# A change to a kernel

A Trainium2 kernel in raw Bass. Each change is traced through the code before it is run; then its result is given, and at the end why.

## The inputs

The reference program's inputs, by name, type and shape:

~~~text
x: float32 [16, 100, 128]
ctx_768: float32 [16, 1444, 96]
L0_attn_wq: float32 [128, 128]
L0_attn_wk: float32 [128, 128]
L0_attn_wv: float32 [128, 128]
L0_xattn_Wq: float32 [128, 1024]
L0_xattn_Wk: float32 [96, 1024]
L0_xattn_Wv: float32 [96, 1024]
L0_xattn_Wo: float32 [1024, 128]
L0_xattn_bo: float32 [128]
L0_ffn_ternary_weight: int32 [128, 128]
L0_ffn_bias: float32 [128]
L0_ffn_act_scale: float32 []
~~~

## The kernel

This version passes the check below. Parts that the changes do not touch are left out, as marked.

~~~python
from contextlib import ExitStack
import concourse.bass as bass
from concourse import mybir
COPIES = [(0, 36, "hi"), (0, 28, "lo"), (0, 36, "hi"), (28, 8, "lo")]
LOW_AT = 64
def decoder_layer(nc, x_in, ctx_in, ctx_last_in, ctxT_in, wself_in, wqT_in, wkT_in, wvT_in, wo_in, bo_in,
                  tern_in, fbias_in, ascale_in, cos_in, sin_in, last_in, out):
    F32, F32R, I32 = mybir.dt.float32, mybir.dt.float32r, mybir.dt.int32
    ALU, ACT, AX = mybir.AluOpType, mybir.ActivationFunctionType, mybir.AxisListType
    B, S, D = x_in.shape
    NK, DC = ctx_in.shape[1:]
    DH, H, _ = wqT_in.shape
    T = B * S
    P = nc.NUM_PARTITIONS
    Q = H * S
    NCH = -(-NK // P)
    FULL = NK // P
    REST = NK - FULL * P
    ROWS = sum(keys for _, keys, _ in COPIES)
    NT = FULL * P + ROWS
    BLK = 4 * S
    PAIR = 2 * BLK
    NB = Q // BLK
    BSTEPS = NCH // 2
    STEPS = NB * BSTEPS
    FILLS = 3
    LAG = 2
    RING = 3
    QT = -(-Q // P)
    FIRST = -(-PAIR // P)
    PIECES = 3
    PW = 482
    PAT = [0, PW, NK - PW]
    QB = H // 4
    PARTS = 4
    EPS = 1e-5
    MAGIC = 1.5 * 2.0 ** 23
    QMAX = 127.0
    FLT_MAX = 3.4028234663852886e38
    LOOPED = B - 4
    assert NCH % 2 == 0 and STEPS % RING == 0 and STEPS % 2 == 0 and Q % PAIR == 0 and BLK <= 512
    assert sum(keys for _, keys, kind in COPIES if kind == "lo") == REST and ROWS <= P
    assert LOW_AT == sum(keys for _, keys, _ in COPIES[:2]) and COPIES[0][1] == COPIES[2][1] == REST
    with ExitStack() as stack:
        def sb(name, shape, dt=F32):
            return stack.enter_context(nc.sbuf_tensor(name, shape, dt))
        def two(name, shape, dt=F32):
            return [sb(f"{name}{i}", shape, dt) for i in range(2)]
        def sem(name):
            return stack.enter_context(nc.semaphore(name))
        X = sb("X", [S, B, D])
        M = sb("M", [D, H, DC])
        G = sb("G", [DC, H, D])
        wqT = sb("wqT", [DH, H, D])
        wkT = sb("wkT", [DH, H, DC])
        wvT = sb("wvT", [DH, H, DC])
        wo = sb("wo", [DH, H, D])
        ident = sb("ident", [P, P])
# ... lines 59 to 68 left out
        minus_half = sb("minus_half", [S, 1])
        q_hi = two("q_hi", [DC + 1, Q], F32R)
        q_lo = two("q_lo", [DC, Q], F32R)
        cT_hi = two("cT_hi", [DC + 1, NCH * P], F32R)
        cT_lo = two("cT_lo", [DC, NCH * P], F32R)
        cN_hi = two("cN_hi", [P, NCH, DC + 2], F32R)
        cN_lo = two("cN_lo", [P, FULL, DC], F32R)
# ... lines 76 to 84 left out
        sums = sb("sums", [H, S])
        rsums = sb("rsums", [H, S])
        o_sb = two("o_sb", [DC + 1, Q])
        rrow = sb("rrow", [1, Q])
        rball = sb("rball", [DC, Q])
        st1, st2, st3 = (sb(f"st{i}", [S, 6]) for i in (1, 2, 3))
        mv1, mv2, mv3 = (sb(f"mv{i}", [S, 2]) for i in (1, 2, 3))
        ve1, ve2, ve3 = (sb(f"ve{i}", [S, 1]) for i in (1, 2, 3))
# ... lines 93 to 98 left out
        V = two("V", [S, D])
# ... lines 100 to 108 left out
        x2T = two("x2T", [D, S])
# ... lines 110 to 115 left out
        banks = stack.enter_context(nc.psum_tensor("banks", [P, 8, 512], F32))
        ST, OUT, MISC, SIDE = 0, 4, 6, 5
# ... lines 118 to 127 left out
        rrow_in_s = sem("rrow_in_s")
        out_s = sem("out_s")
        const_s = sem("const_s")
        mg_ready = sem("mg_ready")
        st_ready = sem("st_ready")
        pv_done = sem("pv_done")
        misc_ready = sem("misc_ready")
        max0_ready = sem("max0_ready")
        m_done, g_done = sem("m_done"), sem("g_done")
        hi_done, exp_done = sem("hi_done"), sem("exp_done")
        o_evac = sem("o_evac")
        qhi_done = sem("qhi_done")
# ... lines 140 to 143 left out
        misc_free = sem("misc_free")
# ... lines 145 to 152 left out
        pchain = sem("pchain")
        cTlo_done, cNlo_done, on_done = sem("cTlo_done"), sem("cNlo_done"), sem("on_done")
        rstd_done = [sem(f"rstd{i}_done") for i in (1, 2, 3)]
        x1b_done, x2b_done = sem("x1b_done"), sem("x2b_done")
        def at_least(eng, s, value):
            if not isinstance(value, int) or value > 0:
                eng.wait_ge(s, value)
        SELF = ("T1", "QK", "V", "S", "PT", "AO", "T2")
        START = [("T1", 0), ("T1", 1), ("QK", 0), ("V", 0), ("QK", 1), ("V", 1), ("S", 0), ("S", 1),
                 ("PT", 0), ("PT", 1), ("AO", 0), ("T2", 0)] + [("q", j) for j in range(QB)] + [
                 ("AO", 1), ("T2", 1), ("negmax_a", 0)]
        NSTART = len(START)
        INPUT = {"QK": ("T1",), "V": ("T1",), "AO": ("PT",), "q": ("T2",), "F": ("T3",)}
        GBANKS = [OUT, SIDE, MISC, MISC + 1]
        RINGED = [SIDE, MISC + 1, MISC]
        BETWEEN = {0: ("q", 2), 1: ("q", 3), 2: ("AO", 1), 4: ("T2", 1)}
        MAXES = [0, 2, 1, 1, 1, 2, 2, 3, 2, 3, 2, 2, 1, 4, 2, 1, 2, 1, 2, 2, 3]
        MAX_END = len(MAXES)
        AT = {s: [] for s in range(STEPS)}
        for what, s in zip(SELF[:-1], (3, 4, 5, 6, 8, 12)):
# ... lines 173 to 179 left out
        AT[MAX_END].append(("negmax", 0, 1))
        for what, s in (("T3", 19), ("F", 20)):
            AT[s].append((what, 0, -1))
        LATE = ("q", "y")
        for j in range(QB):
            AT[(0, 3, 5, 8)[j]].append(("q", j, 1))
        AT[12].append(("y", 0, -1))
        AT[15].append(("T2", 0, 2))
        for s, what, j in ((10, "sums", 0), (11, "yh", 0), (16, "sums", 1), (17, "yh", 1), (21, "sums", 2),
                           (22, "yh", 2)):
# ... lines 190 to 196 left out
        TAIL = [("sums", 3), ("yh", 3), ("T3", 0), ("F", 0)]
        def present(b, away, what=None):
            if away == 0:
                return isinstance(b, int) and b == (0 if what in BATCH_0 else B - 1)
            return not isinstance(b, int) or 0 <= b + away < B
        def length(b):
            return sum(present(b, away, what) for items in AT.values() for what, _, away in items)
        FULLBODY = sum(away != 0 for items in AT.values() for _, _, away in items)
        assert FULLBODY % FILLS == 0
        def base(b):
            if isinstance(b, int):
                return NSTART + sum(length(i) for i in range(b))
            return NSTART + length(0) - FULLBODY + b * FULLBODY
        def ring_bank(use):
            return RINGED[(use - NSTART) % FILLS]
        def body_uses(b):
            k, found = 0, []
            parity = base(b if isinstance(b, int) else 1)
            for items in AT.values():
                found.append([])
                for what, j, away in items:
                    if present(b, away, what):
                        found[-1].append((what, j, away, base(b) + k, ring_bank(parity + k)))
                        k += 1
            return found
        def use_of(b, wanted):
            return next(use for step in body_uses(b) for what, _, _, use, _ in step if what == wanted)
        def batches(eng, body):
            body(0, 0)
            with eng.Fori(0, LOOPED // 2) as i:
                for h in (0, 1):
                    body(i * 2 + (1 + h), 1 - h)
            for b in range(LOOPED + 1, B):
                body(b, b % 2)
        def chunk(s, i):
            return (2 * (s % BSTEPS) + i + FULL) % NCH
        def qtile(t):
            return min(t * P, Q - P)
        class Order:
            def __init__(self, eng, s, each):
                self.eng, self.s, self.each = eng, s, each
                self.count = 0
                self.at = 0
                self.looped = False
# ... lines 241 to 255 left out
            def mark(self, ins):
                ins.then_inc(self.s, 1)
                self.at += 1
            def wait(self):
                self.eng.wait_ge(self.s, self.base + self.at)
            def link(self, ins):
                self.mark(ins)
                self.wait()
        @block.sync
        def _(sp):
# ... lines 266 to 271 left out
            def load_ctx(n):
                sp.dma_start(cT_raw[:, :], ctxT_in[n, :, :]).then_inc(ctx_in_s, 16)
                sp.dma_start(cN_raw[:, 0:FULL, :],
                             ctx_in[n, 0:FULL * P, :].rearrange("(p j) d -> p j d", j=FULL)).then_inc(ctx_in_s, 16)
                sp.dma_start(cN_raw[0:ROWS, FULL, :], ctx_last_in[n, :, :]).then_inc(ctx_in_s, 16)
# ... lines 277 to 284 left out
            def split_done(n):
                sp.wait_ge(cThi_done, 2 * (n + 1))
                sp.wait_ge(cNhi_done, n + 1)
                sp.wait_ge(cTlo_done, n + 1)
                sp.wait_ge(cNlo_done, n + 1)
                sp.wait_ge(last_done, n + 1)
            def move_negmax(n, par, use, first=0):
                sp.wait_ge(misc_free, use + 1)
                full = Q // P
                sp.dma_start(q_hi[par][DC:DC + 1, first * P:full * P].bitcast(F32),
                             negmaxT[0:full - first, :].bitcast(F32)).then_inc(row_in_s, 16)
                sp.dma_start(q_hi[par][DC:DC + 1, full * P:Q].bitcast(F32),
                             negmaxT[full - first:QT - first, P - (Q - full * P):P].bitcast(F32)).then_inc(row_in_s, 16)
            def move_sums(n, par):
                sp.wait_ge(o_evac, NB * (n + 1))
                sp.dma_start(sums[:, :], o_sb[par][DC:DC + 1, :].rearrange("p (h s) -> p h s", h=H)).then_inc(sums_in_s, 16)
                sp.wait_ge(recip_done, n + 1)
                sp.dma_start(rrow[:, :].rearrange("p (h s) -> p h s", h=H), rsums[:, :]).then_inc(rrow_in_s, 16)
            def store(n, par, use):
                sp.wait_ge(misc_free, use + 1)
                sp.dma_start(out[n, :, :], result[par][:, :]).then_inc(out_s, 16)
            split_done(0)
            load_ctx(1)
            sp.wait_ge(misc_free, NSTART)
            sp.dma_start(q_hi[0][DC:DC + 1, 0:FIRST * P].bitcast(F32),
                         negmaxT[0:FIRST, :].bitcast(F32)).then_inc(row_a_in_s, 16)
            def body(b, par):
                ahead = b + 2 if isinstance(b, int) else sp.snap(b + 2)
                before = b - 1 if isinstance(b, int) else sp.snap(b - 1)
                if present(b, 0, "negmax_b"):
                    move_negmax(0, 0, use_of(0, "negmax_b"), FIRST)
                if present(b, -1):
                    move_sums(b - 1, 1 - par)
                if present(b, 2):
                    split_done(b + 1)
                    load_ctx(ahead)
                if present(b, -1):
                    store(before, 1 - par, use_of(b, "F"))
                if present(b, 1):
                    move_negmax(b + 1, 1 - par, use_of(b, "negmax"))
# ... lines 325 to 327 left out
        NCONST = 4 + 2 * 6
        @block.gpsimd
        def _(pool):
            nc.gpsimd.memset(ident[:, :], 0.0).then_inc(pchain, 1)
            nc.gpsimd.memset(mask[:, :], 0.0).then_inc(pchain, 1)
            pool.wait_ge(pchain, 2)
            nc.gpsimd.affine_select(out=ident[:, :], in_=ident[:, :], compare_op=ALU.not_equal, fill=1.0,
# ... lines 335 to 339 left out
            made = [4]
            pool.wait_ge(const_s, 4)
            def constant(view, value):
                nc.gpsimd.memset(view.bitcast(F32), value).then_inc(const_s, 1)
                made[0] += 1
                pool.wait_ge(const_s, made[0])
            def padding(i):
                constant(cT_hi[i][:, NT:NCH * P], 0.0)
                constant(cT_lo[i][:, NT:NCH * P], 0.0)
                constant(cN_hi[i][:, FULL, :], 0.0)
                constant(cT_hi[i][DC:DC + 1, 0:NT], 1.0)
                constant(cN_hi[i][:, 0:FULL, DC:DC + 2], 1.0)
                pool.wait_ge(last_in_s, 16)
                nc.gpsimd.tensor_copy(cN_hi[i][:, FULL, DC:DC + 1], last[:, 1:2]).then_inc(const_s, 1)
                made[0] += 1
                pool.wait_ge(const_s, made[0])
            order = Order(pool, pchain, 4)
            order.count = 2
            order.base = 2
            def power(i, n, ve, mv, rs):
                pool.wait_ge(stats_done[i], n + 1)
                order.link(nc.gpsimd.tensor_tensor(out=ve[:, :], in0=mv[:, 1:2], in1=eps[:, :], op=ALU.add))
                nc.gpsimd.tensor_tensor(out=rs[:, :], in0=ve[:, :], in1=minus_half[:, :],
                                        op=ALU.pow).then_inc(rstd_done[i], 1)
            def residual(n, par):
                nc.gpsimd.tensor_tensor(out=X[:, bass.ds(n, 1), :].rearrange("p a d -> p (a d)"), in0=x1[par][:, :], in1=bo_bc[:, :],
                                        op=ALU.add).then_inc(x1b_done, 1)
            def split_T(n, par, rows_in=0):
                pool.wait_ge(cThi_done, 2 * (n + 1))
                at_least(pool, st_ready, (n - 1) * STEPS)
                half = NT // 2
                nc.gpsimd.tensor_tensor(out=cT_lo[par][:, 0:half], in0=cT_raw[:, 0:half],
                                        in1=cT_hi[par][0:DC, 0:half].bitcast(F32), op=ALU.subtract)
                at_least(pool, rrow_in_s, rows_in * 16)
                nc.gpsimd.tensor_tensor(out=cT_lo[par][:, half:NT], in0=cT_raw[:, half:NT],
                                        in1=cT_hi[par][0:DC, half:NT].bitcast(F32), op=ALU.subtract).then_inc(cTlo_done, 1)
            def split_N(n, par):
                pool.wait_ge(cNhi_done, n + 1)
                at_least(pool, pv_done, (n - 1) * STEPS)
                nc.gpsimd.tensor_tensor(out=cN_lo[par][:, :, :], in0=cN_raw[:, 0:FULL, :],
                                        in1=cN_hi[par][:, 0:FULL, 0:DC].bitcast(F32), op=ALU.subtract).then_inc(cNlo_done, 1)
            def normalize(n, par):
                if isinstance(n, int):
                    pool.wait_ge(rrow_in_s, (n + 1) * 16)
                order.link(nc.gpsimd.partition_broadcast(rball[:, :], rrow[:, :]))
                nc.gpsimd.tensor_tensor(out=o_sb[par][0:DC, :], in0=o_sb[par][0:DC, :], in1=rball[:, :],
                                        op=ALU.mult).then_inc(on_done, 1)
            def ffn_input(n):
                power(2, n, ve3, mv3, rs3)
                nc.gpsimd.tensor_tensor(out=x2b[:, :], in0=x2[:, :], in1=fb_bc[:, :], op=ALU.add).then_inc(x2b_done, 1)
            for n in (0, 1):
                power(0, n, ve1, mv1, rs1)
            padding(0)
            pool.wait_ge(ffn_in_s, 16 * 4)
            power(1, 0, ve2, mv2, rs2)
            residual(0, 0)
# ... lines 396 to 400 left out
            def body(b, par):
                order.enter(b)
                if present(b, 2):
                    power(0, b + 2, ve1, mv1, rs1)
                if present(b, 1):
                    split_T(b + 1, 1 - par, b if present(b, -1) else 0)
                if present(b, -1):
                    normalize(b - 1, 1 - par)
                if present(b, 1):
                    split_N(b + 1, 1 - par)
                if present(b, 2):
                    power(1, b + 2, ve2, mv2, rs2)
                    residual(b + 2, par)
                if present(b, -1):
                    ffn_input(b - 1)
# ... lines 416 to 419 left out
        def _(act):
            def self_exp(n, par):
                act.wait_ge(smax_done, n + 1)
                nc.scalar.activation(sc[par][:, :], sc[par][:, :], ACT.Exp, bias=nsmax[par][:, :],
                                     accum_out=ssum[par][:, :]).then_inc(sexp_done, 1)
            def high_N(n, par, part):
                if part == 0:
                    act.wait_ge(ctx_in_s, (n + 1) * 48)
                    at_least(act, pv_done, (n - 1) * STEPS)
                if part < PARTS - 1:
                    chunks = slice(part * FULL // (PARTS - 1), (part + 1) * FULL // (PARTS - 1))
                    nc.scalar.activation(cN_hi[par][:, chunks, 0:DC], cN_raw[:, chunks, :], ACT.Copy)
                else:
                    nc.scalar.activation(last_hi[:, :], cN_raw[0:ROWS, FULL, :], ACT.Copy).then_inc(cNhi_done, 1)
            def high_q(n, par, j, use, bank):
                act.wait_ge(misc_ready, use + 1)
                nc.scalar.activation(q_hi[par][0:DC, j * BLK:(j + 1) * BLK], banks[0:DC, bank, 0:BLK],
                                     ACT.Copy).then_inc(qhi_done, 1)
            def evacuate(n, par, blk):
                act.wait_ge(pv_done, n * STEPS + (blk + 1) * BSTEPS)
                nc.scalar.activation(o_sb[par][:, blk * BLK:(blk + 1) * BLK], banks[0:DC + 1, OUT, 0:BLK],
                                     ACT.Copy).then_inc(o_evac, 1)
            def g_bank(j):
                act.wait_ge(mg_ready, 5 + j)
                nc.scalar.activation(G[:, 4 * j:4 * j + 4, :],
                                     banks[0:DC, GBANKS[j], :].rearrange("p (h d) -> p h d", h=4),
                                     ACT.Copy).then_inc(g_done, 1)
            for j in range(4):
                if 1 <= j <= 2:
                    self_exp(j - 1, j - 1)
                act.wait_ge(mg_ready, j + 1)
                nc.scalar.activation(M[:, 4 * j:4 * j + 4, :],
                                     banks[:, j, 0:4 * DC].rearrange("p (h d) -> p h d", h=4),
                                     ACT.Copy).then_inc(m_done, 1)
            act.wait_ge(const_s, NCONST // 2 + 2)
            for j in range(QB):
                k = START.index(("q", j))
                high_q(0, 0, j, k, MISC + k % 2)
                if j < 2:
# ... lines 459 to 462 left out
            g_bank(3)
            act.wait_ge(const_s, NCONST)
            def body(b, par):
                at = body_uses(b)
                for s in range(STEPS):
                    n = b * STEPS + s
                    pair = banks[:, ST + 2 * (s % 2):ST + 2 * (s % 2) + 2, 0:BLK]
                    act.wait_ge(st_ready, n + 1)
                    at_least(act, pv_done, n - RING + 1)
                    nc.scalar.activation(pr_hi[:, s % RING, :].rearrange("p (a q) -> p a q", a=2), pair, ACT.Exp,
                                         scale=float(DH) ** -0.5).then_inc(hi_done, 1)
                    nc.scalar.activation(pair, pair, ACT.Exp, scale=float(DH) ** -0.5).then_inc(exp_done, 1)
                    if s == LAG - 1 and present(b, -1):
                        evacuate(b - 1, 1 - par, NB - 1)
                    if s > LAG and s % BSTEPS == LAG - 1:
                        evacuate(b, par, s // BSTEPS - 1)
                    for what, j, away, use, bank in at[s]:
                        if what == "q":
                            high_q(b + 1, 1 - par, j, use, bank)
                    if present(b, 1) and 3 <= s < 3 + PARTS:
                        high_N(b + 1, 1 - par, s - 3)
                    if s == 6 and present(b, 2):
                        self_exp(b + 2, par)
# ... lines 486 to 488 left out
        def _(dve):
# ... lines 490 to 492 left out
            def stats(st, x):
                order.mark(nc.vector.bn_stats(st[:, :], x))
            def aggregate(i, st, mv):
                nc.vector.bn_aggr(mv[:, :], st[:, :]).then_inc(stats_done[i], 1)
            def normalized(i, n, dst, x, mv, rs, done):
                dve.wait_ge(rstd_done[i], n + 1)
                return nc.vector.tensor_scalar(dst, x, mv[:, 0:1], rs[:, :], ALU.subtract, ALU.mult).then_inc(done, 1)
            def row(n):
                return X[:, bass.ds(n, 1), :].rearrange("p a d -> p (a d)")
            def consume(n, par, what, j, use, bank):
                dve.wait_ge(misc_ready, use + 1)
                here = banks[:, bank, :]
                if what == "q":
                    dve.wait_ge(qhi_done, n * QB + j + 1)
                    nc.vector.tensor_tensor(q_lo[par][:, j * BLK:(j + 1) * BLK], here[0:DC, 0:BLK],
                                            q_hi[par][0:DC, j * BLK:(j + 1) * BLK].bitcast(F32),
                                            ALU.subtract).then_inc(misc_free, 1)
                elif what == "max":
                    t, p = divmod(j, PIECES)
# ... lines 512 to 558 left out
                elif what == "AO":
                    order.wait()
                    nc.vector.scalar_tensor_tensor(out=x1[par][:, :], in0=here[0:S, 0:D], scalar=rsum[par][:, :],
                                                   in1=row(n), op0=ALU.mult, op1=ALU.add).then_inc(misc_free, 1)
                    dve.wait_ge(misc_free, use + 1)
                    stats(st2, x1[par][:, :])
                elif what == "T2":
                    nc.vector.tensor_copy(x2T[par][:, :], here[:, 0:S]).then_inc(misc_free, 1)
                elif what == "y":
                    dve.wait_ge(x1b_done, n + 1)
                    nc.vector.tensor_tensor(x2[:, :], here[0:S, 0:D], row(n), ALU.add).then_inc(misc_free, 1)
                    dve.wait_ge(misc_free, use + 1)
                    stats(st3, x2[:, :])
# ... lines 572 to 593 left out
            def quantize(part):
                if part == 0:
                    order.wait()
                    link(nc.vector.tensor_scalar(xneg[:, :], xq[:, :], scl[:, 3:4], 0.0, ALU.mult, ALU.min))
                    link(nc.vector.tensor_scalar(xq[:, :], xq[:, :], scl[:, 3:4], 0.0, ALU.mult, ALU.max))
                elif part == 1:
                    link(nc.vector.scalar_tensor_tensor(out=xq[:, :], in0=xq[:, :], scalar=QMAX, in1=xneg[:, :],
                                                        op0=ALU.min, op1=ALU.add))
                    link(nc.vector.tensor_scalar(xq[:, :], xq[:, :], -QMAX, MAGIC, ALU.max, ALU.add))
                else:
                    nc.vector.tensor_scalar(xq[:, :], xq[:, :], MAGIC, scl[:, 2:3], ALU.subtract,
                                            ALU.mult).then_inc(xd_done, 1)
            def high_T(n, par, half):
                if half == 0:
                    dve.wait_ge(ctx_in_s, (n + 1) * 48)
                    at_least(dve, st_ready, (n - 1) * STEPS)
                keys = slice(half * NT // 2, (half + 1) * NT // 2)
                nc.vector.tensor_copy(cT_hi[par][0:DC, keys], cT_raw[:, keys]).then_inc(cThi_done, 1)
            def last_chunk(n, par):
                dve.wait_ge(cNhi_done, n + 1)
                nc.vector.scalar_tensor_tensor(out=cN_hi[par][0:ROWS, FULL, 0:DC], in0=last_hi[:, :].bitcast(F32),
                                               scalar=last[0:ROWS, 0:1], in1=cN_raw[0:ROWS, FULL, :],
                                               op0=ALU.mult, op1=ALU.add).then_inc(last_done, 1)
            def normalize3(n):
                dve.wait_ge(rstd_done[2], n + 1)
                order.mark(nc.vector.tensor_scalar(xq[:, :], x2[:, :], mv3[:, 0:1], rs3[:, :], ALU.subtract, ALU.mult))
            def start(what, n):
                k = START.index((what, n))
                if what == "q":
                    consume(0, 0, what, n, k, MISC + k % 2)
                else:
                    consume(n, n, what, 0, k, MISC + k % 2)
# ... lines 626 to 677 left out
            def body(b, par):
                at = body_uses(b)
                order.enter(b)
                for s in range(STEPS):
                    n = b * STEPS + s
                    whats = [what for what, *_ in at[s]]
                    if s == 0 and present(b, 1):
                        high_T(b + 1, 1 - par, 0)
                        high_T(b + 1, 1 - par, 1)
                    if present(b, 2):
                        if s == 0:
                            stats(st1, row(b + 2))
                        if s == 2:
                            normalized(0, b + 2, xn1[par][:, :], row(b + 2), mv1, rs1, xn1_done)
                        if s == 13:
                            normalized(1, b + 2, xn2[par][:, :], x1[par][:, :], mv2, rs2, xn2_done)
                    if present(b, -1):
                        if s == 15:
                            normalize3(b - 1)
                        if 16 <= s <= 18:
                            quantize(s - 16)
                    for what, j, away, use, bank in at[s]:
                        if what not in LATE:
                            consume(b + away, par if away % 2 == 0 else 1 - par, what, j, use, bank)
                    y_before = s > 0 and "y" in [what for what, *_ in at[s - 1]]
                    if s == 0 or "AO" in whats or y_before:
                        order.wait()
                    dve.wait_ge(exp_done, n + 1)
                    dve.wait_ge(hi_done, n + 1)
                    at_least(dve, pv_done, n - RING + 1)
                    slot = ST + 2 * (s % 2)
                    if s % BSTEPS == 0:
                        rows = slice(LOW_AT, LOW_AT + REST)
                        nc.vector.tensor_tensor(pr_hi[rows, s % RING, 0:BLK], banks[rows, slot, 0:BLK],
                                                pr_hi[rows, s % RING, 0:BLK].bitcast(F32), ALU.subtract)
                        nc.vector.tensor_tensor(pr_lo[:, s % RING, BLK:PAIR], banks[:, slot + 1, 0:BLK],
                                                pr_hi[:, s % RING, BLK:PAIR].bitcast(F32),
                                                ALU.subtract).then_inc(lo_done, 1)
                    else:
                        nc.vector.tensor_tensor(pr_lo[:, s % RING, :].rearrange("p (a q) -> p a q", a=2),
                                                banks[:, slot:slot + 2, 0:BLK],
                                                pr_hi[:, s % RING, :].bitcast(F32).rearrange("p (a q) -> p a q", a=2),
                                                ALU.subtract).then_inc(lo_done, 1)
                    if s == 10 and present(b, 1):
                        last_chunk(b + 1, 1 - par)
                    if s == 0 and present(b, 2):
                        aggregate(0, st1, mv1)
                    if "AO" in whats:
                        aggregate(1, st2, mv2)
                    if y_before:
                        aggregate(2, st3, mv3)
                    if s == 3 and present(b, -1):
                        dve.wait_ge(sums_in_s, b * 16)
                        nc.vector.reciprocal(rsums[:, :], sums[:, :]).then_inc(recip_done, 1)
                    for what, j, away, use, bank in at[s]:
                        if what in LATE:
                            consume(b + away, par if away % 2 == 0 else 1 - par, what, j, use, bank)
            batches(dve, body)
            order.enter(B)
            for k, (what, j) in enumerate(TAIL):
                if what == "T3":
                    order.wait()
                    aggregate(2, st3, mv3)
                    normalize3(B - 1)
# ... lines 742 to 745 left out
        def _(pe):
            def fill(n, par, what, j, use, bank, behind, ring=FILLS):
# ... lines 748 to 751 left out
                    at_least(pe, misc_free, use - ring + 1)
                here = banks[:, bank, :]
                if what == "q":
                    for i in range(4):
                        h = 4 * j + i
                        mm = nc.tensor.matmul(here[0:DC, i * S:(i + 1) * S], M[:, h, :], x2T[par][:, :],
                                              start=True, stop=True)
                elif what == "max":
                    t, p = divmod(j, PIECES)
                    if j == 0:
                        pe.wait_ge(cThi_done, 2 * (n + 1))
                    bank_of = [(qtile(i) + P - 1) // BLK for i in range(QT)]
                    if p == 0 and (t == 0 or bank_of[t] > bank_of[t - 1]):
                        pe.wait_ge(qhi_done, n * QB + bank_of[t] + 1)
                    mm = nc.tensor.matmul(here[:, 0:PW], q_hi[par][0:DC, qtile(t):qtile(t) + P],
                                          cT_hi[par][0:DC, PAT[p]:PAT[p] + PW], start=True, stop=True)
                elif what == "max_b":
                    t, p = divmod(j, PIECES)
                    mm = nc.tensor.matmul(here[:, 0:PW], q_hi[par][0:DC, qtile(t):qtile(t) + P],
                                          cT_hi[par][0:DC, PAT[p]:PAT[p] + PW], start=True, stop=True)
                elif what == "negmax_a":
                    pe.wait_ge(negmax_a_done, 1)
# ... lines 774 to 799 left out
                    mm = nc.tensor.transpose(here[:, 0:S], xn2[par][:, :], ident[0:S, 0:S])
                elif what == "y":
                    pe.wait_ge(on_done, n + 1)
                    for h in range(H):
                        mm = nc.tensor.matmul(here[0:S, 0:D], o_sb[par][0:DC, h * S:(h + 1) * S], G[:, h, :],
                                              start=(h == 0), stop=(h == H - 1))
                elif what == "sums":
                    pe.wait_ge(o_evac, n * NB + j + 1)
                    for i in range(4):
# ... lines 809 to 824 left out
            def start(what, n):
                k = START.index((what, n))
                behind = [START[k - 1][0]] if k else []
                if what == "q":
                    fill(0, 0, what, n, k, MISC + k % 2, behind, 2)
                else:
                    fill(n, n, what, 0, k, MISC + k % 2, behind, 2)
            def m_bank(j):
                for i in range(4):
                    mm = nc.tensor.matmul(banks[:, j, i * DC:(i + 1) * DC], wqT[:, 4 * j + i, :],
                                          wkT[:, 4 * j + i, :], start=True, stop=True)
                mm.then_inc(mg_ready, 1)
            def g_bank(j):
                if j == 0:
                    pe.wait_ge(wvo_in_s, 32)
                if j == 2:
                    pe.wait_ge(misc_free, NSTART - 1)
                for i in range(4):
                    mm = nc.tensor.matmul(banks[0:DC, GBANKS[j], i * D:(i + 1) * D], wvT[:, 4 * j + i, :],
                                          wo[:, 4 * j + i, :], start=True, stop=True)
                mm.then_inc(mg_ready, 1)
# ... lines 846 to 863 left out
            start("q", 1)
            pe.wait_ge(cThi_done, 2)
            for t in range(FIRST):
                pe.wait_ge(qhi_done, (qtile(t) + P - 1) // BLK + 1)
                at_least(pe, max0_done, t - 1)
                for p in range(PIECES):
                    mm = nc.tensor.matmul(banks[:, PIECES * (t % 2) + p, 0:PW], q_hi[0][0:DC, qtile(t):qtile(t) + P],
                                          cT_hi[0][0:DC, PAT[p]:PAT[p] + PW], start=True, stop=True)
                mm.then_inc(max0_ready, 1)
                if t == 0:
                    g_bank(1)
                    pe.wait_ge(g_done, 2)
                if t in BETWEEN:
                    start(*BETWEEN[t])
                elif t >= FIRST - 2:
                    g_bank(t - FIRST + 4)
            pe.wait_ge(g_done, 4)
            start("negmax_a", 0)
            pe.wait_ge(max0_done, FIRST)
            pe.wait_ge(const_s, NCONST)
            def scores(b, par, s, i):
# ... lines 885 to 888 left out
                    else:
                        pe.wait_ge(row_in_s, (b + 1) * 32)
                    pe.wait_ge(cTlo_done, b + 1)
                if blk == 2 and s % BSTEPS == 0 and i == 0 and isinstance(b, int) and b == 0:
                    pe.wait_ge(row_in_s, 32)
                if i == 0:
                    at_least(pe, lo_done, b * STEPS + s - 1)
# ... lines 896 to 904 left out
                if i == 2:
                    mm.then_inc(st_ready, 1)
            def values(b, par, s, i):
                blk, first = s // BSTEPS, s % BSTEPS == 0
# ... lines 909 to 933 left out
            def body(b, par):
                at = body_uses(b)
                behind = []
                for s in range(STEPS):
                    slots = 6
                    for i in range(6):
                        if i < 3:
                            scores(b, par, s, i)
                        elif s >= LAG:
                            values(b, par, s - LAG, i - 3)
                        elif present(b, -1):
                            values(b - 1, 1 - par, STEPS + s - LAG, i - 3)
                        for what, j, away, use, bank in at[s][i * len(at[s]) // slots:(i + 1) * len(at[s]) // slots]:
                            fill(b + away, par if away % 2 == 0 else 1 - par, what, j, use, bank, behind)
                            behind = [what] + behind[:FILLS - 2]
# ... lines 949 to 954 left out
def kernel(x, ctx_768, L0_attn_wq, L0_attn_wk, L0_attn_wv, L0_xattn_Wq, L0_xattn_Wk, L0_xattn_Wv,
# ... lines 956 to 959 left out
    B, S, D = x.shape
    NK, DC = ctx_768.shape[1:]
    DH = 64
    H = L0_xattn_Wq.shape[1] // DH
    P = 128
    full = NK // P
    ctx = np.asarray(ctx_768)
    rows = np.concatenate([full * P + first + np.arange(keys) for first, keys, _ in COPIES])
# ... lines 968 to 973 left out
    order = np.concatenate([np.arange(0, D, 2), np.arange(1, D, 2)])
# ... lines 975 to 981 left out
    def by_head(w):
        return np.asarray(w).reshape(w.shape[0], H, DH).transpose(2, 1, 0)
# ... lines 984 to 993 left out
    for name, a in named.items():
        a = np.ascontiguousarray(a)
        arrays["in_" + name] = a
        args.append(nc.dram_tensor("in_" + name, a.shape, mybir.dt.from_np(a.dtype), kind="ExternalInput").ap())
    args.append(nc.dram_tensor("out", (B, S, D), mybir.dt.float32, kind="ExternalOutput").ap())
# ... lines 999 to 1002 left out
~~~

## The check

Each version is built for the chip and then run in the instruction-level simulator with its race detector on. The run must end, and the outputs must be finite and agree with the reference within bounds. A version can fail by a data race, a semaphore race, a deadlock, NaN or inf, wrong values, a read of memory that it has not written, or a refusal by the build. The simulator fills memory that was never written with NaN and refuses most reads of bytes that still belong to an earlier tile. The race detector takes semaphore waits and drains, with what follows from them, as order. Queue order serves between TensorE's matmuls and transposes, except in the row-tile case below; on another engine it does not order a compute instruction's write after an earlier compute instruction's read, whatever the distance. It also counts as data races, when nothing orders them, two engines on one PSUM bank and 32-partition quadrant, reads included; two matmuls from different row tiles of one tiling mode into one bank and quadrant; and two Pool instructions in which different Q7 cores both read or both write the same 16 partitions, the cores being counted from each operand's start partition. A wait on an engine's compute instruction covers its earlier compute instructions. Most reads of SBUF or PSUM bytes last written under another tensor's name are refused, padding included.

## Change 1, to the kernel above

~~~diff
--- before.py
+++ after.py
@@ -3,6 +3,9 @@
 from concourse import mybir
 COPIES = [(0, 36, "hi"), (0, 28, "lo"), (0, 36, "hi"), (28, 8, "lo")]
 LOW_AT = 64
+PARTED = [1, 2, 2, 1]
+STACKED = [(0, 0, 96, 0, 0), (1, 0, 32, 0, 96), (1, 32, 64, 1, 0), (2, 0, 64, 1, 64), (2, 64, 32, 2, 0),
+           (3, 0, 96, 2, 32)]
 def decoder_layer(nc, x_in, ctx_in, ctx_last_in, ctxT_in, wself_in, wqT_in, wkT_in, wvT_in, wo_in, bo_in,
                   tern_in, fbias_in, ascale_in, cos_in, sin_in, last_in, out):
     F32, F32R, I32 = mybir.dt.float32, mybir.dt.float32r, mybir.dt.int32
@@ -31,7 +34,7 @@
     PIECES = 3
     PW = 482
     PAT = [0, PW, NK - PW]
-    QB = H // 4
+    KB = 4 * DC // P
     PARTS = 4
     EPS = 1e-5
     MAGIC = 1.5 * 2.0 ** 23
@@ -49,7 +52,7 @@
         def sem(name):
             return stack.enter_context(nc.semaphore(name))
         X = sb("X", [S, B, D])
-        M = sb("M", [D, H, DC])
+        M = sb("M", [D, 4, 4 * DC])
         G = sb("G", [DC, H, D])
         wqT = sb("wqT", [DH, H, D])
         wkT = sb("wkT", [DH, H, DC])
@@ -69,6 +72,8 @@
         minus_half = sb("minus_half", [S, 1])
         q_hi = two("q_hi", [DC + 1, Q], F32R)
         q_lo = two("q_lo", [DC, Q], F32R)
+        qs_hi = sb("qs_hi", [P, KB, BLK], F32R)
+        qs_lo = sb("qs_lo", [P, KB, BLK], F32R)
         cT_hi = two("cT_hi", [DC + 1, NCH * P], F32R)
         cT_lo = two("cT_lo", [DC, NCH * P], F32R)
         cN_hi = two("cN_hi", [P, NCH, DC + 2], F32R)
@@ -85,8 +90,11 @@
         sums = sb("sums", [H, S])
         rsums = sb("rsums", [H, S])
         o_sb = two("o_sb", [DC + 1, Q])
-        rrow = sb("rrow", [1, Q])
-        rball = sb("rball", [DC, Q])
+        rrow = nc.dram_tensor("rrow", [Q], F32).ap()
+        yT = sb("yT", [D, S])
+        G_st = sb("G_st", [P, KB, 4, D])
+        o_st = sb("o_st", [P, KB, BLK])
+        r_st = sb("r_st", [P, KB, BLK])
         st1, st2, st3 = (sb(f"st{i}", [S, 6]) for i in (1, 2, 3))
         mv1, mv2, mv3 = (sb(f"mv{i}", [S, 2]) for i in (1, 2, 3))
         ve1, ve2, ve3 = (sb(f"ve{i}", [S, 1]) for i in (1, 2, 3))
@@ -128,6 +136,9 @@
         rrow_in_s = sem("rrow_in_s")
         out_s = sem("out_s")
         const_s = sem("const_s")
+        qhi_in_s = [sem(f"qhi{i}_in_s") for i in range(4)]
+        qlo_in_s = sem("qlo_in_s")
+        gst_in_s, ost_in_s, rst_in_s = sem("gst_in_s"), sem("ost_in_s"), sem("rst_in_s")
         mg_ready = sem("mg_ready")
         st_ready = sem("st_ready")
         pv_done = sem("pv_done")
@@ -159,13 +170,13 @@
                 eng.wait_ge(s, value)
         SELF = ("T1", "QK", "V", "S", "PT", "AO", "T2")
         START = [("T1", 0), ("T1", 1), ("QK", 0), ("V", 0), ("QK", 1), ("V", 1), ("S", 0), ("S", 1),
-                 ("PT", 0), ("PT", 1), ("AO", 0), ("T2", 0)] + [("q", j) for j in range(QB)] + [
+                 ("PT", 0), ("PT", 1), ("AO", 0), ("T2", 0)] + [("q", j) for j in range(KB)] + [
                  ("AO", 1), ("T2", 1), ("negmax_a", 0)]
         NSTART = len(START)
-        INPUT = {"QK": ("T1",), "V": ("T1",), "AO": ("PT",), "q": ("T2",), "F": ("T3",)}
+        INPUT = {"QK": ("T1",), "V": ("T1",), "AO": ("PT",), "q": ("T2",), "F": ("T3",), "yT": ("y",)}
         GBANKS = [OUT, SIDE, MISC, MISC + 1]
         RINGED = [SIDE, MISC + 1, MISC]
-        BETWEEN = {0: ("q", 2), 1: ("q", 3), 2: ("AO", 1), 4: ("T2", 1)}
+        BETWEEN = {0: ("q", 2), 2: ("AO", 1), 4: ("T2", 1)}
         MAXES = [0, 2, 1, 1, 1, 2, 2, 3, 2, 3, 2, 2, 1, 4, 2, 1, 2, 1, 2, 2, 3]
         MAX_END = len(MAXES)
         AT = {s: [] for s in range(STEPS)}
@@ -180,10 +191,11 @@
         AT[MAX_END].append(("negmax", 0, 1))
         for what, s in (("T3", 19), ("F", 20)):
             AT[s].append((what, 0, -1))
-        LATE = ("q", "y")
-        for j in range(QB):
-            AT[(0, 3, 5, 8)[j]].append(("q", j, 1))
-        AT[12].append(("y", 0, -1))
+        LATE = ("q", "y", "yT")
+        for j in range(KB):
+            AT[j].append(("q", j, 1))
+        AT[11].append(("y", 0, -1))
+        AT[12].append(("yT", 0, -1))
         AT[15].append(("T2", 0, 2))
         for s, what, j in ((10, "sums", 0), (11, "yh", 0), (16, "sums", 1), (17, "yh", 1), (21, "sums", 2),
                            (22, "yh", 2)):
@@ -219,8 +231,8 @@
                         found[-1].append((what, j, away, base(b) + k, ring_bank(parity + k)))
                         k += 1
             return found
-        def use_of(b, wanted):
-            return next(use for step in body_uses(b) for what, _, _, use, _ in step if what == wanted)
+        def use_of(b, wanted, number=0):
+            return next(use for step in body_uses(b) for what, j, _, use, _ in step if (what, j) == (wanted, number))
         def batches(eng, body):
             body(0, 0)
             with eng.Fori(0, LOOPED // 2) as i:
@@ -295,26 +307,59 @@
                              negmaxT[0:full - first, :].bitcast(F32)).then_inc(row_in_s, 16)
                 sp.dma_start(q_hi[par][DC:DC + 1, full * P:Q].bitcast(F32),
                              negmaxT[full - first:QT - first, P - (Q - full * P):P].bitcast(F32)).then_inc(row_in_s, 16)
-            def move_sums(n, par):
+            def move_q(n, par, use, j):
+                sp.wait_ge(qhi_done, n * KB + j + 1)
+                for i, row, rows, k, to in STACKED:
+                    if k == j:
+                        sp.dma_start(q_hi[par][row:row + rows, i * BLK:(i + 1) * BLK].bitcast(F32),
+                                     qs_hi[to:to + rows, k, :].bitcast(F32)).then_inc(qhi_in_s[i], 16)
+                sp.wait_ge(misc_free, use + 1)
+                for i, row, rows, k, to in STACKED:
+                    if k == j:
+                        sp.dma_start(q_lo[par][row:row + rows, i * BLK:(i + 1) * BLK].bitcast(F32),
+                                     qs_lo[to:to + rows, k, :].bitcast(F32)).then_inc(qlo_in_s, 16)
+            def move_out(n, par, y_use):
                 sp.wait_ge(o_evac, NB * (n + 1))
                 sp.dma_start(sums[:, :], o_sb[par][DC:DC + 1, :].rearrange("p (h s) -> p h s", h=H)).then_inc(sums_in_s, 16)
+                if y_use is not None:
+                    sp.wait_ge(misc_ready, y_use + 1)
+                for i, row, rows, k, to in STACKED:
+                    sp.dma_start(o_st[to:to + rows, k, :],
+                                 o_sb[par][row:row + rows, i * BLK:(i + 1) * BLK]).then_inc(ost_in_s, 16)
+            def move_sums(n):
                 sp.wait_ge(recip_done, n + 1)
-                sp.dma_start(rrow[:, :].rearrange("p (h s) -> p h s", h=H), rsums[:, :]).then_inc(rrow_in_s, 16)
+                sp.dma_start(rrow.rearrange("(h s) -> h s", h=H), rsums[:, :]).then_inc(rrow_in_s, 16)
+                sp.wait_ge(rrow_in_s, (n + 1) * 16)
+                for i, row, rows, k, to in STACKED:
+                    sp.dma_start(r_st[to:to + rows, k, :],
+                                 rrow[i * BLK:(i + 1) * BLK].rearrange("(a q) -> a q", a=1).to_broadcast([rows, BLK])).then_inc(rst_in_s, 16)
             def store(n, par, use):
                 sp.wait_ge(misc_free, use + 1)
                 sp.dma_start(out[n, :, :], result[par][:, :]).then_inc(out_s, 16)
+            for j in range(KB):
+                move_q(0, 0, START.index(("q", j)), j)
             split_done(0)
             load_ctx(1)
             sp.wait_ge(misc_free, NSTART)
             sp.dma_start(q_hi[0][DC:DC + 1, 0:FIRST * P].bitcast(F32),
                          negmaxT[0:FIRST, :].bitcast(F32)).then_inc(row_a_in_s, 16)
+            sp.wait_ge(g_done, 4)
+            for i, row, rows, k, to in STACKED:
+                sp.dma_start(G_st[to:to + rows, k, :, :], G[row:row + rows, 4 * i:4 * i + 4, :]).then_inc(gst_in_s, 16)
             def body(b, par):
                 ahead = b + 2 if isinstance(b, int) else sp.snap(b + 2)
                 before = b - 1 if isinstance(b, int) else sp.snap(b - 1)
                 if present(b, 0, "negmax_b"):
                     move_negmax(0, 0, use_of(0, "negmax_b"), FIRST)
+                if present(b, 1):
+                    move_q(b + 1, 1 - par, use_of(b, "q"), 0)
                 if present(b, -1):
-                    move_sums(b - 1, 1 - par)
+                    move_out(b - 1, 1 - par, use_of(b - 1, "y") if present(b, -2) else None)
+                if present(b, 1):
+                    for j in range(1, KB):
+                        move_q(b + 1, 1 - par, use_of(b, "q", j), j)
+                if present(b, -1):
+                    move_sums(b - 1)
                 if present(b, 2):
                     split_done(b + 1)
                     load_ctx(ahead)
@@ -353,7 +398,7 @@
                 nc.gpsimd.tensor_copy(cN_hi[i][:, FULL, DC:DC + 1], last[:, 1:2]).then_inc(const_s, 1)
                 made[0] += 1
                 pool.wait_ge(const_s, made[0])
-            order = Order(pool, pchain, 4)
+            order = Order(pool, pchain, 3)
             order.count = 2
             order.base = 2
             def power(i, n, ve, mv, rs):
@@ -379,10 +424,9 @@
                 nc.gpsimd.tensor_tensor(out=cN_lo[par][:, :, :], in0=cN_raw[:, 0:FULL, :],
                                         in1=cN_hi[par][:, 0:FULL, 0:DC].bitcast(F32), op=ALU.subtract).then_inc(cNlo_done, 1)
             def normalize(n, par):
-                if isinstance(n, int):
-                    pool.wait_ge(rrow_in_s, (n + 1) * 16)
-                order.link(nc.gpsimd.partition_broadcast(rball[:, :], rrow[:, :]))
-                nc.gpsimd.tensor_tensor(out=o_sb[par][0:DC, :], in0=o_sb[par][0:DC, :], in1=rball[:, :],
+                pool.wait_ge(ost_in_s, (n + 1) * 16 * len(STACKED))
+                pool.wait_ge(rst_in_s, (n + 1) * 16 * len(STACKED))
+                nc.gpsimd.tensor_tensor(out=o_st[:, :, :], in0=o_st[:, :, :], in1=r_st[:, :, :],
                                         op=ALU.mult).then_inc(on_done, 1)
             def ffn_input(n):
                 power(2, n, ve3, mv3, rs3)
@@ -433,8 +477,10 @@
                     nc.scalar.activation(last_hi[:, :], cN_raw[0:ROWS, FULL, :], ACT.Copy).then_inc(cNhi_done, 1)
             def high_q(n, par, j, use, bank):
                 act.wait_ge(misc_ready, use + 1)
-                nc.scalar.activation(q_hi[par][0:DC, j * BLK:(j + 1) * BLK], banks[0:DC, bank, 0:BLK],
-                                     ACT.Copy).then_inc(qhi_done, 1)
+                if j == 0:
+                    for i in range(4):
+                        at_least(act, qhi_in_s[i], n * 16 * PARTED[i])
+                nc.scalar.activation(qs_hi[:, j, :], banks[:, bank, 0:BLK], ACT.Copy).then_inc(qhi_done, 1)
             def evacuate(n, par, blk):
                 act.wait_ge(pv_done, n * STEPS + (blk + 1) * BSTEPS)
                 nc.scalar.activation(o_sb[par][:, blk * BLK:(blk + 1) * BLK], banks[0:DC + 1, OUT, 0:BLK],
@@ -448,11 +494,11 @@
                 if 1 <= j <= 2:
                     self_exp(j - 1, j - 1)
                 act.wait_ge(mg_ready, j + 1)
-                nc.scalar.activation(M[:, 4 * j:4 * j + 4, :],
+                nc.scalar.activation(M[:, :, j * DC:(j + 1) * DC],
                                      banks[:, j, 0:4 * DC].rearrange("p (h d) -> p h d", h=4),
                                      ACT.Copy).then_inc(m_done, 1)
             act.wait_ge(const_s, NCONST // 2 + 2)
-            for j in range(QB):
+            for j in range(KB):
                 k = START.index(("q", j))
                 high_q(0, 0, j, k, MISC + k % 2)
                 if j < 2:
@@ -503,9 +549,10 @@
                 dve.wait_ge(misc_ready, use + 1)
                 here = banks[:, bank, :]
                 if what == "q":
-                    dve.wait_ge(qhi_done, n * QB + j + 1)
-                    nc.vector.tensor_tensor(q_lo[par][:, j * BLK:(j + 1) * BLK], here[0:DC, 0:BLK],
-                                            q_hi[par][0:DC, j * BLK:(j + 1) * BLK].bitcast(F32),
+                    dve.wait_ge(qhi_done, n * KB + j + 1)
+                    if j == 0:
+                        at_least(dve, qlo_in_s, n * 16 * len(STACKED))
+                    nc.vector.tensor_tensor(qs_lo[:, j, :], here[:, 0:BLK], qs_hi[:, j, :].bitcast(F32),
                                             ALU.subtract).then_inc(misc_free, 1)
                 elif what == "max":
                     t, p = divmod(j, PIECES)
@@ -565,6 +612,8 @@
                 elif what == "T2":
                     nc.vector.tensor_copy(x2T[par][:, :], here[:, 0:S]).then_inc(misc_free, 1)
                 elif what == "y":
+                    nc.vector.tensor_copy(yT[:, :], here[:, 0:S]).then_inc(misc_free, 1)
+                elif what == "yT":
                     dve.wait_ge(x1b_done, n + 1)
                     nc.vector.tensor_tensor(x2[:, :], here[0:S, 0:D], row(n), ALU.add).then_inc(misc_free, 1)
                     dve.wait_ge(misc_free, use + 1)
@@ -699,7 +748,7 @@
                     for what, j, away, use, bank in at[s]:
                         if what not in LATE:
                             consume(b + away, par if away % 2 == 0 else 1 - par, what, j, use, bank)
-                    y_before = s > 0 and "y" in [what for what, *_ in at[s - 1]]
+                    y_before = s > 0 and "yT" in [what for what, *_ in at[s - 1]]
                     if s == 0 or "AO" in whats or y_before:
                         order.wait()
                     dve.wait_ge(exp_done, n + 1)
@@ -726,7 +775,7 @@
                         aggregate(1, st2, mv2)
                     if y_before:
                         aggregate(2, st3, mv3)
-                    if s == 3 and present(b, -1):
+                    if s == 5 and present(b, -1):
                         dve.wait_ge(sums_in_s, b * 16)
                         nc.vector.reciprocal(rsums[:, :], sums[:, :]).then_inc(recip_done, 1)
                     for what, j, away, use, bank in at[s]:
@@ -752,9 +801,8 @@
                     at_least(pe, misc_free, use - ring + 1)
                 here = banks[:, bank, :]
                 if what == "q":
-                    for i in range(4):
-                        h = 4 * j + i
-                        mm = nc.tensor.matmul(here[0:DC, i * S:(i + 1) * S], M[:, h, :], x2T[par][:, :],
+                    for g in range(4):
+                        mm = nc.tensor.matmul(here[:, g * S:(g + 1) * S], M[:, g, j * P:(j + 1) * P], x2T[par][:, :],
                                               start=True, stop=True)
                 elif what == "max":
                     t, p = divmod(j, PIECES)
@@ -762,11 +810,14 @@
                         pe.wait_ge(cThi_done, 2 * (n + 1))
                     bank_of = [(qtile(i) + P - 1) // BLK for i in range(QT)]
                     if p == 0 and (t == 0 or bank_of[t] > bank_of[t - 1]):
-                        pe.wait_ge(qhi_done, n * QB + bank_of[t] + 1)
+                        pe.wait_ge(qhi_in_s[bank_of[t]], (n + 1) * 16 * PARTED[bank_of[t]])
                     mm = nc.tensor.matmul(here[:, 0:PW], q_hi[par][0:DC, qtile(t):qtile(t) + P],
                                           cT_hi[par][0:DC, PAT[p]:PAT[p] + PW], start=True, stop=True)
                 elif what == "max_b":
                     t, p = divmod(j, PIECES)
+                    if j == FIRST * PIECES:
+                        pe.wait_ge(qhi_in_s[2], 16 * PARTED[2])
+                        pe.wait_ge(qhi_in_s[3], 16 * PARTED[3])
                     mm = nc.tensor.matmul(here[:, 0:PW], q_hi[par][0:DC, qtile(t):qtile(t) + P],
                                           cT_hi[par][0:DC, PAT[p]:PAT[p] + PW], start=True, stop=True)
                 elif what == "negmax_a":
@@ -800,9 +851,14 @@
                     mm = nc.tensor.transpose(here[:, 0:S], xn2[par][:, :], ident[0:S, 0:S])
                 elif what == "y":
                     pe.wait_ge(on_done, n + 1)
-                    for h in range(H):
-                        mm = nc.tensor.matmul(here[0:S, 0:D], o_sb[par][0:DC, h * S:(h + 1) * S], G[:, h, :],
-                                              start=(h == 0), stop=(h == H - 1))
+                    if isinstance(n, int):
+                        pe.wait_ge(gst_in_s, 16 * len(STACKED))
+                    for h in range(4):
+                        for k in range(KB):
+                            mm = nc.tensor.matmul(here[:, 0:S], G_st[:, k, h, :], o_st[:, k, h * S:(h + 1) * S],
+                                                  start=(h == 0 and k == 0), stop=(h == 3 and k == KB - 1))
+                elif what == "yT":
+                    mm = nc.tensor.transpose(here[0:S, 0:D], yT[:, :], ident[:, :])
                 elif what == "sums":
                     pe.wait_ge(o_evac, n * NB + j + 1)
                     for i in range(4):
@@ -864,7 +920,7 @@
             start("q", 1)
             pe.wait_ge(cThi_done, 2)
             for t in range(FIRST):
-                pe.wait_ge(qhi_done, (qtile(t) + P - 1) // BLK + 1)
+                pe.wait_ge(qhi_in_s[(qtile(t) + P - 1) // BLK], 16 * PARTED[(qtile(t) + P - 1) // BLK])
                 at_least(pe, max0_done, t - 1)
                 for p in range(PIECES):
                     mm = nc.tensor.matmul(banks[:, PIECES * (t % 2) + p, 0:PW], q_hi[0][0:DC, qtile(t):qtile(t) + P],
@@ -889,6 +945,7 @@
                     else:
                         pe.wait_ge(row_in_s, (b + 1) * 32)
                     pe.wait_ge(cTlo_done, b + 1)
+                    pe.wait_ge(qlo_in_s, (b + 1) * 16 * len(STACKED))
                 if blk == 2 and s % BSTEPS == 0 and i == 0 and isinstance(b, int) and b == 0:
                     pe.wait_ge(row_in_s, 32)
                 if i == 0:
~~~

### Trace

1. Hunks in order.
 - Constants `PARTED`, `STACKED`; `QB` becomes `KB = 4 * DC // P`.
 - `M` reshaped to `[D, 4, 4 * DC]`; new SBUF `qs_hi`, `qs_lo`, `yT`, `G_st`, `o_st`, `r_st`; `rrow` moves to DRAM; `rball` goes.
 - New semaphores `qhi_in_s[0..3]`, `qlo_in_s`, `gst_in_s`, `ost_in_s`, `rst_in_s`.
 - `START` has three q entries; `BETWEEN` loses `("q", 3)`; q sits at steps 0, 1, 2; y at 11, yT at 12.
 - SP: `move_q`, `move_out`, a new `move_sums`, G_st copies, a new order in `body`.
 - Pool: `Order(..., 3)`, `normalize` on the stacked tiles.
 - ACT and DVE: q goes through `qs_hi`/`qs_lo`, `yT` copy, reciprocal at s == 5.
 - PE: stacked q and y matmuls, yT transpose, waits on `qhi_in_s`, `qlo_in_s`, `gst_in_s`.

2. Shapes. Four blocks filling three 128-row tiles give DC = 96, KB = 3. The PAT pieces and REST = 36 fit NK = 1444, so NCH = 12, BSTEPS = 6. `MAXES` sums to 39 = 13 · 3, so QT = 13 and S is near 100 (BLK = 400, Q = 1600, FIRST = 7, STEPS = 24).

3. Does the stacking keep heads in place? ACT writes `M[:, :, j*DC:(j+1)*DC]` from bank j, so `M[:, g, 96j+r]` is head 4j+g. Tile k takes columns 128k..128k+127. Block 1 starts at 96: 32 rows in tile 0 at 96, 64 in tile 1 at 0. Block 2 starts at 192: 64 rows in tile 1 at 64, 32 in tile 2. Block 3 starts at 288: tile 2 at 32. `STACKED` says exactly this, and `PARTED` = 1, 2, 2, 1 counts its pieces. G_st and o_st use the same table, so y sums 12 products of K = 128 in one group. The values agree.

4. Does the shorter `START` break the bank ring? NSTART = 18 and negmax_a is use 17 in MISC+1. Use 19 is also MISC+1 and its ring wait is only misc_free ≥ 17, which does not cover use 17. Before it, though, come the scores of batch 0, which read row DC of `q_hi[0]`. SP writes that row only after `sp.wait_ge(misc_free, NSTART)`. The wait on `row_a_in_s` falls in omitted lines of scores, so this place is not charged.

5. Buffer reuse. `qs_hi` is rewritten after `at_least(act, qhi_in_s[i], n * 16 * PARTED[i])`, `qs_lo` after `qlo_in_s` n · 96. `o_st` is refilled after misc_ready passes the former y. For b = 1 in the loop that value falls inside body 0's uses, so it can be met. `r_st` and `rrow` follow the same y through on_done. Pool links per full body are power 0, power 1, power 2 = 3, which matches `Order(pool, pchain, 3)`.

6. y to yT: `INPUT` names y for yT and `behind` holds two entries. With two or more fills in between, the ring wait covers y. In the last body yh shares step 11 with y; the order there is in omitted lines and is not guessed.

7. Is G_st ordered before its first reader? SP increments `gst_in_s` six times. The only wait is under `if isinstance(n, int): pe.wait_ge(gst_in_s, ...)`. Body 0 has no y, since its away is -1. The first y is in the Fori, where n = b-1 is symbolic, so no wait is emitted. Whether later waits on other SP DMAs settle it is left open: the Trainium skill's DMA page says that completion is not FIFO per issuing engine, but also that a semaphore increment lands only after every earlier write from that SDMA engine. Unless they do, this is an unordered write and read in batch 1's body.

8. Does the q path through SP close a cycle? Formerly PE's max fill waited for `qhi_done`, an ACT count. Now it is `pe.wait_ge(qhi_in_s[bank_of[t]], (n + 1) * 16 * PARTED[bank_of[t]])`. In body 0 the items with away 1 belong to batch 1. For t = 0 the value is 2 · 16 · 1 = 32. Batch 0 supplied 16; the other 16 come from `move_q(1, 1, use_of(0, "q"), 0)`.

9. SP's body 0 begins with `if present(b, 0, "negmax_b"): move_negmax(0, 0, use_of(0, "negmax_b"), FIRST)`, which opens with `sp.wait_ge(misc_free, use + 1)`. `move_q(b + 1, ...)` comes only after it in SP's program, and a wait on SP holds everything behind it. So batch 1's block 0 cannot reach `q_hi[1]` until DVE has freed negmax_b.

10. Where is negmax_b on PE? It needs the batch-0 tiles 7 to 12: 6 · 3 = 18 max_b fills and their DVE maxima. Its deadline is the wait `row_in_s` 32 at blk 2, i = 0, which is s = 12. `MAXES` starts 0, 2, 1, so the first batch-1 max comes at s = 1. The lines that place max, max_b and negmax_b are omitted. Unless all 18 max_b fills and negmax_b precede the first max, PE stops at that max.

11. Run it under that placement. PE at body 0, step 1: wait `qhi_in_s[0]` ≥ 32, value 16. SP: wait misc_free ≥ use(negmax_b)+1. DVE: `dve.wait_ge(misc_ready, use + 1)` for that max, or for later fills. ACT has already done batch 1's `high_q` 0, but no DMA moves it. PE can fill negmax_b only after the max: PE waits for SP, SP for DVE, DVE for PE. The old code had no such edge, because ACT fed `q_hi` directly and SP could sleep on negmax_b harmlessly.

12. Do steady bodies share this? In body b ≥ 1 SP's first q move is `move_q(b + 1, ..., 0)`, before `move_out`. SP's former waits were for F (step 20) and negmax (step 21) of the body before. PE has issued both by then, so the cycle belongs to body 0 alone. At startup SP moves all three q tiles before `split_done(0)`. Tile 6 waits for block 2, whose tile k = 2 is started at t = 0, so the preface advances.

13. Weighing. The stall of steps 8 to 11 is met in body 0, on every schedule, given the spread of max_b that the step-12 deadline and `MAXES` suggest. The G_st race of step 7, if there is one, would come one body later. The likely forecast is a hang, with a possible data race behind it if the hidden placement avoids the cycle.

Verdict before the run: it deadlocks (chance of passing: 17 in 100).

### Result

The version deadlocked.

~~~text
DeadlockException: Deadlock detected!
simulate(): machine quiescent with 54 timeline(s) still parked — deadlock:
  core 0 I-105: parked on SemWait { wait: SyncWait { sync_type: semaphore, id: 138, ant_name: Some("misc_free"), wait_mode: sem_ge_imm, wait_value: Some(62), wait_reg: None }, receive_overhead_ns: 0 }
  core 0 I-1742: parked on SemWait { wait: SyncWait { sync_type: semaphore, id: 125, ant_name: Some("misc_ready"), wait_mode: sem_ge_imm, wait_value: Some(22), wait_reg: None }, receive_overhead_ns: 7 }
  core 0 I-3826: parked on SemWait { wait: SyncWait { sync_type: semaphore, id: 114, ant_name: Some("qhi0_in_s"), wait_mode: sem_ge_imm, wait_value: Some(32), wait_reg: None }, receive_overhead_ns: 29 }
[cut]
~~~

## Trying a fix

Steps 8 to 11 found it: `misc_free` 62 is SP's wait for `negmax_b` (use 61), `qhi0_in_s` 32 is PE's wait at the max fill, `misc_ready` 22 is likely DVE's. The message is cut. `move_q` must precede that wait. A `gst_in_s` wait is put before the loop.

~~~diff
--- before.py
+++ after.py
@@ -350,6 +350,4 @@
                 ahead = b + 2 if isinstance(b, int) else sp.snap(b + 2)
                 before = b - 1 if isinstance(b, int) else sp.snap(b - 1)
-                if present(b, 0, "negmax_b"):
-                    move_negmax(0, 0, use_of(0, "negmax_b"), FIRST)
                 if present(b, 1):
                     move_q(b + 1, 1 - par, use_of(b, "q"), 0)
@@ -359,4 +357,6 @@
                     for j in range(1, KB):
                         move_q(b + 1, 1 - par, use_of(b, "q", j), j)
+                if present(b, 0, "negmax_b"):
+                    move_negmax(0, 0, use_of(0, "negmax_b"), FIRST)
                 if present(b, -1):
                     move_sums(b - 1)
@@ -852,6 +852,4 @@
                 elif what == "y":
                     pe.wait_ge(on_done, n + 1)
-                    if isinstance(n, int):
-                        pe.wait_ge(gst_in_s, 16 * len(STACKED))
                     for h in range(4):
                         for k in range(KB):
@@ -938,4 +936,5 @@
             pe.wait_ge(max0_done, FIRST)
             pe.wait_ge(const_s, NCONST)
+            pe.wait_ge(gst_in_s, 16 * len(STACKED))
             def scores(b, par, s, i):
                 blk = s // BSTEPS
~~~

The q fills of steps 0 to 2 need nothing from `negmax_b`, so SP can finish all three `move_q` calls and then sleep on `misc_free` 62, ahead of the `row_in_s` wait at step 12. The `gst_in_s` wait of 96 hangs on `g_done` and the freed `negmax_a`, both reachable from PE's preface. The risks are a bank or ordering fault that the hang hid, above all around use 19, and left-out lines. Chance of passing: 76 in 100.

The patched version passed the check.

The run confirms that the hang is gone (not run on a chip). Moving `move_negmax` behind the `move_q` calls cures it. The two `gst_in_s` hunks play no part in it. Their wait stands before body 0, which has no y, and gives up overlap of the `G_st` copies with batch 0; dropping the `isinstance` condition at y would wait later. DVE was a guess, marked likely.

## Why change 1 failed

The rule comes from the code: a wait holds every later instruction of its engine's program. Before the change SP also began with this wait, harmlessly, because the max waited for `qhi_done`, an ACT count. A chip would hang too (not run); the Trainium skill's page on debugging hangs names unsatisfiable semaphore waits as a cause.

The trace in hindsight. Steps 8 to 11 decided it and hold. Step 10 leaned on left-out lines for the place of negmax_b; the awaited count puts it at use 61, 40 uses behind use 21. Step 7's "unordered write and read in batch 1's body" was not seen: the failing version hung before it could show, and the patched version waits for the copies before body 0. B is 16, so the loop runs; but PE's y waits for `on_done`, and Pool waits before it for the full `ost_in_s` count of `o_st` copies that SP issues behind the `G_st` copies with the same row counts, so those orders the copies too. Step 2's shapes are inferred, but 39 = 13 · 3 and `NSTART` 18 recount correctly.

To carry over. When data that one engine waits for starts to travel by a DMA that another engine issues, list every wait ahead of that DMA in the issuing engine's program. Check that none needs, directly or through other engines, work that the waiting engine issues only after its own wait; a harmless early wait can become a cycle.
